# A change to a kernel

A Trainium2 kernel in raw Bass. Each change is traced through the code before it is run; then its result is given, and at the end why.

## The inputs

From the reference program:

~~~python
kernel_name = 'mk_xattn_ffn_d4_seqx_r8_3d7530'
~~~

The reference program's inputs, by name, type and shape:

~~~text
x: float32 [64, 64, 128]
ctx_1024: float32 [64, 64, 128]
L0_xattn_Wq: float32 [128, 128]
L0_xattn_bq: float32 [128]
L0_xattn_Wk: float32 [128, 128]
L0_xattn_bk: float32 [128]
L0_xattn_Wv: float32 [128, 128]
L0_xattn_bv: float32 [128]
L0_xattn_Wo: float32 [128, 128]
L0_xattn_bo: float32 [128]
L0_ffn_router_w: float32 [8, 128]
L0_ffn_expert_w1: float32 [8, 512, 128]
L0_ffn_expert_b1: float32 [8, 512]
L0_ffn_expert_w2: float32 [8, 128, 512]
L0_ffn_expert_b2: float32 [8, 128]
L1_xattn_Wq: float32 [128, 128]
L1_xattn_bq: float32 [128]
L1_xattn_Wk: float32 [128, 128]
L1_xattn_bk: float32 [128]
L1_xattn_Wv: float32 [128, 128]
L1_xattn_bv: float32 [128]
L1_xattn_Wo: float32 [128, 128]
L1_xattn_bo: float32 [128]
L1_ffn_router_w: float32 [16, 128]
L1_ffn_router_b: float32 [16]
L1_ffn_w1: float32 [16, 128, 512]
L1_ffn_b1: float32 [16, 512]
L1_ffn_w2: float32 [16, 512, 128]
L1_ffn_b2: float32 [16, 128]
L2_xattn_igate_w: float32 [8, 384]
L2_xattn_igate_b: float32 [8]
L2_xattn_fgate_w: float32 [8, 384]
L2_xattn_fgate_b: float32 [8]
L2_xattn_out_w: float32 [128]
L2_ffn_Wr: float32 [8, 128]
L2_ffn_W1: float32 [8, 128, 512]
L2_ffn_b1: float32 [8, 512]
L2_ffn_W2: float32 [8, 512, 128]
L2_ffn_b2: float32 [8, 128]
L2_ffn_fw1: float32 [128, 512]
L2_ffn_fb1: float32 [512]
L2_ffn_fw2: float32 [512, 128]
L2_ffn_fb2: float32 [128]
L3_xattn_Wq: float32 [128, 128]
L3_xattn_bq: float32 [128]
L3_xattn_Wk: float32 [128, 128]
L3_xattn_bk: float32 [128]
L3_xattn_Wv: float32 [128, 128]
L3_xattn_bv: float32 [128]
L3_xattn_Wo: float32 [128, 128]
L3_xattn_bo: float32 [128]
L3_ffn_w1: float32 [512, 128]
L3_ffn_conv_w: float32 [512, 1, 3]
L3_ffn_conv_b: float32 [512]
L3_ffn_w2: float32 [128, 512]
~~~

## The kernel

This version passes the check below. Parts that the changes do not touch are left out, as marked.

~~~python
import numpy as np
from contextlib import ExitStack
import concourse.bass as bass
from concourse import mybir
FP32 = mybir.dt.float32
BF16 = mybir.dt.bfloat16
F16 = mybir.dt.float16
I32 = mybir.dt.int32
U32 = mybir.dt.uint32
ALU = mybir.AluOpType
ACT = mybir.ActivationFunctionType
AX = mybir.AxisListType
B, S, C = 64, 64, 128
TOK = B * S
P = 128
TILES = TOK // P
GT = 4
GROUP = GT * P
NG = TILES // GT
PAIRS = GT
LN_EPS = 1e-5
FF = 512
FK = FF // P
# ... lines 24 to 26 left out
        self.engine, self.sem, self.n = engine, sem, 0
# ... lines 28 to 35 left out
class Kit:
    def __init__(self, nc, A, ctx):
# ... lines 38 to 43 left out
        self.normed = nc.dram_tensor("normed_rows", (TOK, C), FP32, kind="Internal").ap()
# ... lines 45 to 47 left out
        self.ident = sb("identity", [P, P])
# ... lines 49 to 57 left out
def scoped(nc, stack, tag):
    sb = lambda name, shape, dt=FP32: stack.enter_context(nc.sbuf_tensor(f"{tag}_{name}", shape, dt))
    ps = lambda name, shape, dt=FP32: stack.enter_context(nc.psum_tensor(f"{tag}_{name}", shape, dt))
# ... lines 61 to 66 left out
    def sem(name):
        taken.append(nc.alloc_semaphore(name=f"{tag}_{name}"))
        return taken[-1]
# ... lines 70 to 83 left out
class Inputs:
    def __init__(self, kit, sem):
        self.kit, self.ident_in, self.loaded = kit, sem("ident_in"), sem("loaded")
        self.x_in = [sem(f"x_in{g}") for g in range(NG)]
    def load_x(self, sp, groups):
        x = self.kit.A["x"].rearrange("(t p) c -> p t c", p=P)
        for g in groups:
            sp.dma_start(self.kit.X[:, g * GT:(g + 1) * GT, :], x[:, g * GT:(g + 1) * GT, :]).then_inc(self.x_in[g], 16)
    def load_constants(self, sp):
        kit, A = self.kit, self.kit.A
# ... lines 94 to 98 left out
        kit, nc = self.kit, self.kit.nc
# ... lines 100 to 102 left out
class Fetched:
    RING = 2 * GT
    def __init__(self, kit, tag, sb, sem):
        self.kit, self.nc, self.rows_there = kit, kit.nc, MOES[tag].tiles * P
        self.rows = sb("rows", [P, self.RING, TOP_K, C])
        self.halved, self.added = sem("halved"), sem("added")
        self.here = [sem(f"here{i}") for i in range(self.RING)]
    def fetch(self, pool, f):
        slot = f % self.RING
        if f >= self.RING:
            pool.wait_ge(self.added, (f - self.RING) // 2 + 1)
# ... lines 114 to 117 left out
    def add(self, v, pair):
        X = self.kit.X
        for k in range(TOP_K):
            for f in (2 * pair, 2 * pair + 1):
                slot = f % self.RING
                if k == 0:
                    v.wait_ge(self.here[slot], 16 * TOP_K * (f // self.RING + 1))
                ins = self.nc.vector.scalar_tensor_tensor(X[:, f, :], self.rows[:, slot, k, :], self.kit.gate[:, k, f:f + 1], X[:, f, :], ALU.mult, ALU.add)
            if k == 0:
                ins.then_inc(self.halved, 1)
                v.wait_ge(self.halved, pair + 1)
        ins.then_inc(self.added, 1)
def mha(kit, tag, experts=None, ahead=None, ternary=None):
    nc, A = kit.nc, kit.A
    H, DH = 16, C // 16
# ... lines 133 to 139 stand in the diff
        W = {n: sb(n, [C, C]) for n in ("Wq", "Wk", "Wv", "Wo")}
        bias = {n: sb(n, [C, 1]) for n in ("bq", "bk", "bv")}
        bo = sb("bo", [P, C])
        cT = [sb(f"cT{i}", [C, GROUP]) for i in range(2)]
        stats, mv, var, rstd, shift = sb("stats", [P, GT, 6]), sb("mv", [P, GT, 2]), sb("var", [P, GT]), sb("rstd", [P, GT]), sb("shift", [P, GT])
        xn, xnT = sb("xn", [P, GT, C]), sb("xnT", [C, GROUP])
        QT, KT = [sb(f"QT{i}", [C, GROUP]) for i in range(2)], [sb(f"KT{i}", [C, GROUP]) for i in range(2)]
        Km, V2 = [sb(f"Km{i}", [C, NB, HH, S]) for i in range(2)], sb("V2", [P, V_RING * NB, HP, VW])
        D, PT = [sb(f"D{i}", [P, H * S]) for i in range(2)], sb("PT", [P, H * S])
        mx, rs = sb("mx", [P, 2, H]), sb("rs", [P, 2, HP, 2])
        O, OT = [sb(f"O{i}", [P, HP, 2, DH]) for i in range(2)], sb("OT", [C, P])
        ysb = [sb(f"ysb{i}", [P, C]) for i in range(2)]
# ... lines 152 to 158 stand in the diff
        s_ps, mx_ready, d_ready, t_ps, pT_ready, o_ps, rs_ready, o_ready, oT_ps, oT_ready, y_ps, y_out, y_added = (
            sem(n) for n in "s_ps mx_ready d_ready t_ps pT_ready o_ps rs_ready o_ready oT_ps oT_ready y_ps y_out y_added".split())
        X = kit.X
        results = Fetched(kit, experts, sb, sem) if experts else None
        inputs = None if experts else Inputs(kit, sem)
        weights = TernaryWeights(kit, *ternary, sb, sem) if ternary else None
        WEIGH_AT = GT
# ... lines 166 to 171 stand in the diff
            if inputs:
                inputs.load_x(sp, range(1))
            def context(g):
                s = g % 2
# ... lines 176 to 178 left out
            def keys(g):
                s = g % 2
                if g < 2:
                    sp.wait_ge(keys_blank[g], 1)
# ... lines 183 to 199 stand in the diff
                    inputs.load_constants(sp)
                if ahead and 2 <= g < 2 + PARTS:
                    load_experts(kit, sp, ahead, g - 2, PARTS)
            sp.wait_ge(rest_in, 16 * 6)
# ... lines 204 to 206 left out
        def _(pool):
            def roots(g):
                pool.wait_ge(var_ready, g + 1)
                if g >= 1:
                    pool.wait_ge(xn_ready, g)
                nc.gpsimd.tensor_tensor(rstd[:, :], var[:, :], kit.minus_half[:, :], ALU.pow).then_inc(rstd_ready, 1)
            def add_bias(g):
                pool.wait_ge(rest_in, 16 * 6)
                pool.wait_ge(xn_ready, g + 1)
                x = X[:, g * GT:(g + 1) * GT, :]
                nc.gpsimd.tensor_tensor(x, x, bo[:, :].unsqueeze(1).to_broadcast([P, GT, C]), ALU.add).then_inc(bo_added, 1)
            def add_y(j):
                pool.wait_ge(bo_added, j // GT + 1)
# ... lines 220 to 234 stand in the diff
                    add_y(n - 3)
                if inputs and n == 2 * GT:
                    inputs.lay_out(pool)
                if weights and 0 <= n - WEIGH_AT < weights.SPLIT:
                    weights.split_bias(pool, n - WEIGH_AT)
        @block.scalar
        def _(act):
            def copy_y(j):
# ... lines 243 to 245 left out
                nc.scalar.activation(ysb[j % 2][:, :], p_y[:, P:P + C], ACT.Copy).then_inc(y_out, 1)
            def exponential(j, h):
# ... lines 248 to 250 left out
                nc.scalar.activation(PT[:, h * 512:(h + 1) * 512], p_t[:, :], ACT.Exp, scale=SCALE).then_inc(pT_ready, 1)
            def turned(j):
                act.wait_ge(oT_ps, j + 1)
                if j >= 1:
                    act.wait_ge(y_ps, j)
                nc.scalar.activation(OT[:, :], p_y[:, 0:P], ACT.Identity, bias=bias["bv"][:, :]).then_inc(oT_ready, 1)
# ... lines 257 to 263 stand in the diff
                    act.wait_ge(v_blank, 3)
                act.wait_ge(v_ps, g + 1)
                if g >= V_RING:
                    act.wait_ge(o_ps, GT * (g - V_RING) + GT)
                slots = V2[:, g % V_RING * NB:(g % V_RING + 1) * NB].rearrange("p (t e) i c -> p t e i c", e=2)
                for e in range(2):
                    for a in range(2):
# ... lines 271 to 293 stand in the diff
                act.dma_start(W[n][:, :], A[f"{tag}_{n}"]).then_inc(rest_in, 16)
            for n in ("bq", "bv"):
                act.dma_start(bias[n][:, :], A[f"{tag}_{n}"].rearrange("(c a) -> c a", a=1)).then_inc(rest_in, 16)
            act.dma_start(bo[:, :], A[f"{tag}_bo"].rearrange("(a c) -> a c", a=1).to_broadcast([P, C])).then_inc(rest_in, 16)
            if weights:
                weights.load(act)
            act.wait_ge(k_in, 16 * 2)
# ... lines 301 to 323 stand in the diff
            by_head = lambda j: p_s[j % 2][:, :].rearrange("p (h k) -> p h k", k=S)
            def largest(j):
                v.wait_ge(s_ps, j + 1)
                nc.vector.tensor_reduce(mx[:, j % 2, :], by_head(j), AX.X, ALU.max).then_inc(mx_ready, 1)
            def subtract(j):
# ... lines 329 to 331 left out
                nc.vector.tensor_tensor(D[j % 2][:, :].rearrange("p (h k) -> p h k", k=S), by_head(j),
                                        mx[:, j % 2, :].unsqueeze(2).to_broadcast([P, H, S]), ALU.subtract).then_inc(d_ready, 1)
            def inverse_sums(j):
                v.wait_ge(o_ps, j + 1)
                nc.vector.reciprocal(rs[:, j % 2, :, :], po[:, :, 2 * DH:VW]).then_inc(rs_ready, 1)
            def weighted(j):
# ... lines 338 to 340 left out
                nc.vector.tensor_tensor(O[j % 2][:, :, :, :], po[:, :, 0:2 * DH].rearrange("p i (a c) -> p i a c", c=DH),
                                        rs[:, j % 2, :, :].unsqueeze(3).to_broadcast([P, HP, 2, DH]), ALU.mult).then_inc(o_ready, 1)
            def statistics(g):
                if inputs:
                    v.wait_ge(inputs.x_in[g], 16)
                else:
                    v.wait_ge(results.added, 2 * g + 2)
# ... lines 348 to 351 left out
                if g >= 1:
                    v.wait_ge(shift_ready, g)
# ... lines 354 to 360 left out
            def shifts(g):
                v.wait_ge(rstd_ready, g + 1)
                if g >= 1:
                    v.wait_ge(xn_ready, g)
                nc.vector.scalar_tensor_tensor(shift[:, :], mv[:, :, 0], -1.0, rstd[:, :], ALU.mult, ALU.mult).then_inc(shift_ready, 1)
            def blank_keys(i):
                nc.vector.memset(Km[i][:, :, :, :], 0.0).then_inc(keys_blank[i], 1)
            if inputs:
                nc.vector.memset(kit.minus_half[:, :], -0.5)
            else:
                blank_keys(0)
            nc.vector.memset(V2[:, :, :, :], 0.0).then_inc(v_blank, 1)
            v.wait_ge(v_blank, 1)
# ... lines 374 to 381 stand in the diff
                    inverse_sums(n - 1)
                if weights and n == WEIGH_AT + weights.SUMMED:
                    weights.mean(v, p_o)
                if tile(n + 1):
# ... lines 386 to 400 stand in the diff
        def _(pe):
# ... lines 402 to 408 stand in the diff
                for b in range(2):
                    for r in range(2):
                        half = slice(r * S, (r + 1) * S)
                        ins = nc.tensor.matmul(p_s[j % 2][b * S:(b + 1) * S, r * 512:(r + 1) * 512], QT[g % 2][half, t * P + b * S:t * P + (b + 1) * S],
                                               Km[g % 2][half, t * 2 + b], start=True, stop=True)
                ins.then_inc(s_ps, 1)
            def weigh(j):
                g, t = j // GT, j % GT
                if t == 0:
                    pe.wait_ge(v_ready, g + 1)
                if j >= 1:
                    pe.wait_ge(o_ready, j)
                if weights and j + 1 == WEIGH_AT + weights.SUMMED:
                    weights.total(pe, p_o)
                for h in range(2):
                    pe.wait_ge(pT_ready, 2 * j + h + 1)
                    for i in range(4 * h, 4 * h + 4):
                        for b in range(2):
                            ins = nc.tensor.matmul(p_o[b * S:(b + 1) * S, i * VW:(i + 1) * VW], PT[:, i * P + b * S:i * P + (b + 1) * S],
                                                   V2[:, g % V_RING * NB + t * 2 + b, i, :], start=True, stop=True)
                ins.then_inc(o_ps, 1)
            def output(j):
                pe.wait_ge(oT_ready, j + 1)
                nc.tensor.matmul(p_y[:, P:P + C], OT[:, :], W["Wo"][:, :], start=True, stop=True).then_inc(y_ps, 1)
            def turn(j, h):
# ... lines 434 to 436 left out
                for i in range(4):
                    ins = nc.tensor.transpose(p_t[:, i * P:(i + 1) * P], D[j % 2][:, (4 * h + i) * P:(4 * h + i + 1) * P], kit.ident[:, :])
                ins.then_inc(t_ps, 1)
            def turn_back(j):
                pe.wait_ge(o_ready, j + 1)
                if j >= 1:
                    pe.wait_ge(y_out, j)
# ... lines 444 to 450 stand in the diff
                if g == 0:
                    pe.wait_ge(rest_in, 16 * 6)
                pe.wait_ge(kT_ready, g + 1)
                for t in range(GT):
                    ins = nc.tensor.matmul(p_j[:, t * C:(t + 1) * C], cT[g % 2][:, t * P:(t + 1) * P], W["Wv"][:, :], start=True, stop=True)
                ins.then_inc(v_ps, 1)
# ... lines 457 to 470 stand in the diff
                    scores(n + 1)
                if tile(n - 1):
# ... lines 473 to 490 stand in the diff
    def __init__(self, routed, cap, fallback, gates):
        self.routed, self.cap, self.fallback, self.gates = routed, cap, fallback, gates
        self.experts = routed + fallback
        most = TOK * TOP_K // P + self.experts - 1
# ... lines 495 to 504 left out
        kit.W1, kit.W2 = sb("w1", [C, E, FF]), sb("w2", [P, E, FK, C])
        kit.B1, kit.B2 = sb("b1", [P, E, FK]), sb("b2", [P, E, C])
        mix()
        moe(kit, tag)
def load_experts(kit, engine, tag, part=0, parts=1):
    A, E = kit.A, MOES[tag].experts
    some = slice(part * E // parts, (part + 1) * E // parts)
# ... lines 512 to 518 left out
def moe(kit, tag):
    nc = kit.nc
    with ExitStack() as st:
# ... lines 522 to 525 left out
        r.kept, r.weight, r.spread, r.spill = sb("kept", [P, 2, TILES]), sb("weight", [P, 2, TILES]), sb("spread", [P, TILES, MOES[tag].routed]), sb("spill", [P, TILES])
# ... lines 527 to 539 left out
def router(kit, tag, r):
    nc, A, m = kit.nc, kit.A, MOES[tag]
    E = m.routed
    with ExitStack() as st:
        sb, ps, sem = scoped(nc, st, tag + "_r")
# ... lines 545 to 549 left out
        xn, xnT = sb("xn", [P, TILES, C]), [sb(f"xnT{i}", [C, GROUP]) for i in range(2)]
        top_i = sb("top_i", [P, TILES, 8], U32)
        p_x, p_l = [ps(f"p_x{i}", [P, GROUP]) for i in range(2)], [ps(f"p_l{i}", [P, 512]) for i in range(2)]
        weights, halves_set, dve, var_ready, rstd_ready, shift_ready = (
            sem(n) for n in "weights halves_set dve var_ready rstd_ready shift_ready".split())
        xn_ready, xT_ps, xnT_ready, logits_ps, lg_read, topped, kept = (
            sem(n) for n in "xn_ready xT_ps xnT_ready logits_ps lg_read topped kept".split())
# ... lines 557 to 561 left out
        part = lambda q: slice(q * PART, (q + 1) * PART)
        @block.sync
        def _(sp):
            sp.dma_start(wr[:, :], A[f"{tag}_router_w"]).then_inc(weights, 16)
            sp.dma_start(br[:, :], A[f"{tag}_router_b"].rearrange("(a c) -> a c", a=1).to_broadcast([P, E])).then_inc(weights, 16)
            for g in range(NG):
                sp.wait_ge(xn_ready, g + 1)
                sp.dma_start(kit.normed[g * GROUP:(g + 1) * GROUP, :].rearrange("(t p) c -> p t c", p=P), xn[:, g * GT:(g + 1) * GT, :]).then_inc(kept, 16)
            sp.wait_ge(kept, 16 * NG)
# ... lines 571 to 578 left out
        def _(pe):
            pe.wait_ge(weights, N_WEIGHTS)
            for g in range(NG + 1):
                if g < NG:
                    pe.wait_ge(xn_ready, g + 1)
                    if g >= 2:
                        pe.wait_ge(xnT_ready, g - 1)
                    for j in range(GT):
                        ins = nc.tensor.transpose(p_x[g % 2][:, j * P:(j + 1) * P], xn[:, g * GT + j, :], kit.ident[:, :])
                    ins.then_inc(xT_ps, 1)
                if g >= 1:
                    t = (g - 1) % 2
                    pe.wait_ge(xnT_ready, g)
                    if g >= 3:
                        pe.wait_ge(lg_read, g - 2)
                    for j in range(GT):
                        ins = nc.tensor.matmul(p_l[t][:, j * E:(j + 1) * E], xnT[t][:, j * P:(j + 1) * P], wr[:, :], start=True, stop=True)
                    ins.then_inc(logits_ps, 1)
        @block.scalar
        def _(act):
            for g in range(NG + 1):
                if g < NG:
                    act.wait_ge(shift_ready, g * GT // PART + 1)
                    for t in range(g * GT, (g + 1) * GT):
                        ins = nc.scalar.activation(xn[:, t, :], X[:, t, :], ACT.Identity, bias=shift[:, t:t + 1], scale=rstd[:, t:t + 1])
                    ins.then_inc(xn_ready, 1)
                if g >= 1:
                    t = (g - 1) % 2
                    act.wait_ge(xT_ps, g)
                    if g >= 3:
                        act.wait_ge(logits_ps, g - 2)
                    nc.scalar.activation(xnT[t][:, :], p_x[t][:, :], ACT.Copy).then_inc(xnT_ready, 1)
        @block.vector
        def _(v):
            def center(q):
                v.wait_ge(rstd_ready, q + 1)
                nc.vector.scalar_tensor_tensor(shift[:, part(q)], mv[:, part(q), 0], -1.0, rstd[:, part(q)], ALU.mult, ALU.mult).then_inc(shift_ready, 1)
# ... lines 616 to 634 left out
            for g in range(NG):
                tiles = slice(g * GT, (g + 1) * GT)
# ... lines 637 to 645 left out
            index(NG - 1).then_inc(topped, 1)
            v.wait_ge(topped, 2 * NG)
            nc.vector.tensor_copy(r.chosen[:, :, :], top_i[:, :, 0:TOP_K]).then_inc(topped, 1)
            v.wait_ge(topped, 2 * NG + 1)
def plan(kit, tag, r):
    nc, m = kit.nc, MOES[tag]
    E, R, T = m.experts, m.routed, TILES
    with ExitStack() as st:
        sb, ps, sem = scoped(nc, st, tag + "_p")
# ... lines 655 to 658 left out
        ex, pr, kp, open_ = r.spread, r.weight, r.kept, r.open
        sl, over = sb("sl", [P, 2, T]), sb("over", [P, T])
        at = [pos, tot]
# ... lines 662 to 667 left out
        dve, counted, exps, asked = sem("dve"), sem("counted"), sem("exps"), sem("asked")
# ... lines 669 to 676 left out
        def _(pe):
            for n in range(ROUNDS):
                pe.wait_ge(asked, n + 1)
# ... lines 680 to 684 left out
        def _(v):
# ... lines 686 to 706 left out
            if not m.fallback:
                tt(both[:, :, :], M[0][:, :, :], M[1][:, :, :], ALU.add).then_inc(asked, 1)
# ... lines 709 to 717 left out
            else:
                c.step(tt(row[:, 0:R, :], M[0][:, 0:R, :], M[1][:, 0:R, :], ALU.add))
                for e in range(E):
                    if e < R:
                        tt(both[:, e, :], row[:, e, :], open_[:, :], ALU.mult).then_inc(asked, 1)
                    else:
                        ts(both[:, e, :], open_[:, :], -1.0, 1.0, ALU.mult, ALU.add).then_inc(asked, 1)
# ... lines 725 to 747 left out
            for k in range(TOP_K):
                c.done(nc.vector.tensor_reduce(kp[:, k, :], M[k][:, :, :].rearrange("p e t -> p t e"), AX.X, ALU.add))
                c.done(tt(at[k][:, :, :], M[k][:, :, :], row[:, :, :], ALU.mult))
            c.sync()
            for k in range(TOP_K):
                c.done(nc.vector.tensor_reduce(sl[:, k, :], at[k][:, :, :].rearrange("p e t -> p t e"), AX.X, ALU.add))
# ... lines 754 to 767 left out
def gates(kit, tag, r, v, done):
# ... lines 769 to 771 left out
    ex, pr, kp, open_, es, den = r.spread, r.weight, r.kept, r.open, r.sum, r.den
# ... lines 773 to 798 left out
def list_tokens(kit, tag, r):
    nc, T = kit.nc, MOES[tag].tiles
    Q = GT * TOP_K
    with ExitStack() as st:
        sb, ps, sem = scoped(nc, st, tag + "_l")
# ... lines 804 to 809 left out
        def _(v):
            for n in range(NG):
# ... lines 812 to 821 left out
            v.wait_ge(summed, NG)
# ... lines 823 to 825 left out
        def _(pe):
            for n in range(NG):
                pe.wait_ge(rows_ready, n + 1)
                pe.wait_ge(tokens_ready, n + 1)
                for q in range(Q):
                    ins = nc.tensor.matmul(p_rows[:, 0:T], at_row[n % 2][:, :, q], token_at[n % 2][:, :, q],
                                           start=(n == 0 and q == 0), stop=(n == NG - 1 and q == Q - 1))
                ins.then_inc(summed, 1)
def run_experts(kit, tag, r):
    nc, m = kit.nc, MOES[tag]
    T, D = m.tiles, 4
    with ExitStack() as st:
        sb, ps, sem = scoped(nc, st, tag + "_e")
# ... lines 839 to 848 left out
        def experts_of(engine, first, n):
            inside = [i for i in range(first, first + n) if 0 <= i < T] if isinstance(first, int) else None
            tiles = r.tile_expert[0:1, bass.ds(first, n)] if inside is None else r.tile_expert[0:1, inside[0]:inside[-1] + 1]
            _, found = nc.values_load_multi_w_load_instructions(
                tiles, engines=[engine.engine], min_val=0, max_val=m.experts - 1,
                skip_runtime_bounds_check_because="a count of experts held to at most the last one when it is made")
# ... lines 855 to 889 left out
        def _(act):
            act.wait_ge(*experts)
            def step(n, s, expert, u, live, after):
                if live(n + 3):
                    if after(n + 3, D):
                        act.wait_ge(h_ps, n)
                    nc.scalar.activation(w1[(s + 3) % D][:, :], kit.W1[:, bass.ds(expert[u], 1), :].squeeze(1), ACT.Copy).then_inc(w1_ready, 1)
# ... lines 897 to 924 left out
        def _(pe):
            pe.wait_ge(*experts)
            def step(n, s, expert, u, live, after):
# ... lines 928 to 935 left out
                if live(n + 2):
# ... lines 937 to 939 left out
                    nc.tensor.transpose(p_x[s % 2][:, 0:P], xin[:, (s + 2) % D, :], kit.ident[:, :]).then_inc(x_ps, 1)
# ... lines 941 to 949 left out
class Results:
    def __init__(self, kit, tag, sb, sem):
        self.kit, self.nc, self.rows_there = kit, kit.nc, MOES[tag].tiles * P
        self.rows, self.where = ([sb(f"{n}{i}", shape, dt) for i in range(2)] for n, shape, dt in (
            ("rows", [P, GT, TOP_K, C], FP32), ("where", [P, GT, TOP_K], I32)))
        self.staged, self.halved, self.added = sem("staged"), sem("halved"), sem("added")
# ... lines 956 to 958 left out
    def add(self, v, g, s, live):
        nc, X = self.nc, self.kit.X
        for k in range(TOP_K):
            for j in range(GT):
                if k == 0:
                    v.wait_ge(self.here[s][j], 16 * (g - s) + 32)
                t = bass.ds(g * GT + j, 1)
                x = X[:, t, :].squeeze(1)
                ins = nc.vector.scalar_tensor_tensor(x, self.rows[s][:, j, k, :], self.kit.gate[:, k, t], x, ALU.mult, ALU.add)
            if k == 0:
                ins.then_inc(self.halved, 1)
                v.wait_ge(self.halved, g + 1)
        ins.then_inc(self.added, 1)
        v.wait_ge(self.added, g + 1)
        if live(g + 2):
            self.stage(g + 2, s)
        self.kit.passed(v)
    def fetch(self, pool, g, s, after):
        pool.wait_ge(self.staged, g + 1)
        if after(g, 2):
            pool.wait_ge(self.added, g - 1)
# ... lines 980 to 985 left out
def attention(kit, tag, experts, ahead):
    nc, A = kit.nc, kit.A
    SCALE = C ** -0.5
    NB = GROUP // S
    with ExitStack() as st:
        sb, ps, sem = scoped(nc, st, tag)
        w = {n: sb(n, [C, C]) for n in ("Wq", "Wk", "Wv", "Wo")}
        bias = {n: sb(n, [C, 1]) for n in ("bq", "bk", "bv")}
# ... lines 994 to 996 left out
        xn = [sb(f"xn{i}", [P, GT, C]) for i in range(2)]
        xnT = sb("xnT", [C, TOK])
        QT, KT, V = ([sb(f"{n}{i}", shape) for i in range(2)] for n, shape in (("QT", [C, GROUP]), ("KT", [C, GROUP]), ("V", [S, NB * C])))
# ... lines 1000 to 1003 left out
        kv_in, rest_in, dve, var_ready, std_ready, rstd_ready = (sem(n) for n in ("kv_in", "rest_in", "dve", "var_ready", "std_ready", "rstd_ready"))
# ... lines 1005 to 1010 left out
        results = Results(kit, experts, sb, sem)
# ... lines 1012 to 1016 left out
        def _(sp):
            for n in ("Wk", "Wv"):
                sp.dma_start(w[n][:, :], A[f"{tag}_{n}"]).then_inc(kv_in, 16)
            for n in ("Wq", "Wo"):
                sp.dma_start(w[n][:, :], A[f"{tag}_{n}"]).then_inc(rest_in, 16)
            for n in bias:
                sp.dma_start(bias[n][:, :], A[f"{tag}_{n}"].rearrange("(c a) -> c a", a=1)).then_inc(rest_in, 16)
            sp.wait_ge(bo_cleared, 1)
            sp.dma_start(bo[0:1, :], A[f"{tag}_bo"].rearrange("(a c) -> a c", a=1)).then_inc(rest_in, 16)
# ... lines 1026 to 1040 left out
        def _(act):
            act.wait_ge(rest_in, 96)
            LOADS = (0, 1, 4, 5, 6, 7)
            def step(n, s, live, after):
# ... lines 1045 to 1055 left out
                if live(n):
# ... lines 1057 to 1059 left out
                    nc.scalar.activation(V[s][:, :], p_v[0:S, :], ACT.Copy).then_inc(v_ready, 1)
                if live(n + 1):
                    act.wait_ge(xT_ps, n + 2)
                    nc.scalar.activation(xnT[:, group(n + 1)], p_x[:, :], ACT.Copy).then_inc(xnT_ready, 1)
                if live(n - 1):
                    act.wait_ge(t_ps, n)
                    nc.scalar.activation(PT[:, :], p_st[0:S, :], ACT.Copy).then_inc(pT_ready, 1)
                if live(n + 1):
                    act.wait_ge(q_ps, n + 2)
                    if after(n + 1, 2):
                        act.wait_ge(s_ps, n)
                    nc.scalar.activation(QT[t][:, :], p_q[:, :], ACT.Identity, bias=bias["bq"][:, :]).then_inc(qT_ready, 1)
            run(act, step)
        @block.vector
        def _(v):
# ... lines 1075 to 1079 left out
            v.wait_ge(rest_in, 96)
            tt, ts = nc.vector.tensor_tensor, nc.vector.tensor_scalar
            def step(n, s, live, after):
# ... lines 1083 to 1104 left out
                if live(n):
# ... lines 1106 to 1108 left out
                    ts(KT[s][:, :], p_k[:, :], bias["bk"][:, :], None, ALU.add).then_inc(kT_ready, 1)
# ... lines 1110 to 1116 left out
                if live(n - 2):
# ... lines 1118 to 1120 left out
                    nc.vector.scalar_tensor_tensor(aT[:, :], p_a[:, :], bias["bv"][:, :], xnT[:, group(m)], ALU.add, ALU.add).then_inc(a_ready, 1)
                if live(n + 2):
# ... lines 1123 to 1125 left out
                    if after(n + 2, 2):
                        v.wait_ge(xT_ps, n + 1)
                    for j in range(GT):
                        ins = ts(xn[s][:, j, :], x(j), mv[:, j, 0:1], rstd[:, j:j + 1], ALU.subtract, ALU.mult)
                    ins.then_inc(xn_ready, 1)
# ... lines 1131 to 1137 left out
        def _(pe):
            pe.sem_inc(y_ps, 1)
            pe.wait_ge(rest_in, 96)
            pe.wait_ge(kv_in, 32)
            def step(n, s, live, after):
                t = 1 - s
                if live(n - 1):
                    pe.wait_ge(qT_ready, n)
                    pe.wait_ge(kT_ready, n)
# ... lines 1147 to 1154 left out
                if live(n):
                    pe.wait_ge(ctx_in[s], 8 * (n - s) + 16)
                    if after(n, 1):
                        pe.wait_ge(kT_ready, n)
                    nc.tensor.matmul(p_k[:, :], w["Wk"][:, :], cT[s][:, :], start=True, stop=True).then_inc(k_ps, 1)
                    if after(n, 1):
                        pe.wait_ge(v_ready, n)
# ... lines 1162 to 1165 left out
                if live(n - 2):
                    m = n - 2
                    pe.wait_ge(v_ready, m + 1)
# ... lines 1169 to 1174 left out
                if live(n + 1):
                    pe.wait_ge(xn_ready, n + 2)
                    if after(n + 1, 1):
                        pe.wait_ge(xnT_ready, n + 1)
                    for j in range(GT):
                        ins = nc.tensor.transpose(p_x[:, j * P:(j + 1) * P], xn[t][:, j, :], kit.ident[:, :])
                    ins.then_inc(xT_ps, 1)
# ... lines 1182 to 1197 left out
                if live(n + 1):
                    pe.wait_ge(xnT_ready, n + 2)
                    if after(n + 1, 1):
                        pe.wait_ge(qT_ready, n + 1)
                    nc.tensor.matmul(p_q[:, :], w["Wq"][:, :], xnT[:, group(n + 1)], start=True, stop=True).then_inc(q_ps, 1)
            run(pe, step)
def mlstm(kit, tag, experts, ahead):
    nc, A = kit.nc, kit.A
    H, DH = 8, 16
    HH, HP = H // 2, H // 2
    VW = 2 * DH + 2
    NB = GROUP // S
    EPS = 1e-6
    FAR = 1e30
    HALVES, CHUNKS = 2, 8
    CHUNK = 2 * P
    ROWS = H * CHUNKS
# ... lines 1215 to 1217 left out
    with ExitStack() as st:
        sb, ps, sem = scoped(nc, st, tag)
# ... lines 1220 to 1225 left out
        QT, V2 = sb("QT", [C, TOK]), sb("V2", [P, B, HP, VW])
# ... lines 1227 to 1230 left out
        xn = [sb(f"xn{i}", [P, GT, C]) for i in range(2)]
        fg, ig, soft, cs, minus_g, minus_m = (sb(n, [P, CHUNK]) for n in "fg ig soft cs minus_g minus_m".split())
        low = soft
        Km, right = [sb(f"Km{i}", [C, NB, HH, S]) for i in range(2)], [sb(f"right{i}", [P, NB, HH, S]) for i in range(2)]
# ... lines 1235 to 1239 left out
        p_x, p_g, p_t, p_o = (ps(n, [P, 512]) for n in ("p_x", "p_g", "p_t", "p_o"))
# ... lines 1241 to 1245 left out
        keys_in, right_in = [sem(f"keys_in{i}") for i in range(2)], [sem(f"right_in{i}") for i in range(2)]
        stored = sem("stored")
        dve, var_ready, std_ready, shift_ready, xn_ready, xT_ps, qT_ready, v_made, g_ps, kv_done = (
            sem(n) for n in "dve var_ready std_ready shift_ready xn_ready xT_ps qT_ready v_made g_ps kv_done".split())
        fi_ready, abs_ready, exp_ready, log_ready, chained, low_ready, low_ps, en_exp, en_ready = (
            sem(n) for n in "fi_ready abs_ready exp_ready log_ready chained low_ready low_ps en_exp en_ready".split())
        d_ps, s_ps, e_ready, c_ready, t_ps, cT_ready, o_ps, sums_ready, normed, cen_ready, sq_ready, hv_ready, root_ready, hr_ready, scaled, halves_set, last_scaled, y_added = (
            sem(n) for n in "d_ps s_ps e_ready c_ready t_ps cT_ready o_ps sums_ready normed cen_ready sq_ready hv_ready root_ready hr_ready scaled halves_set last_scaled y_added".split())
        X = kit.X
        results = Fetched(kit, experts, sb, sem)
# ... lines 1256 to 1261 left out
        def _(sp):
# ... lines 1263 to 1277 left out
            def keys(g):
# ... lines 1279 to 1281 left out
                for i in range(H):
                    q = slice(i * DH, (i + 1) * DH)
                    sp.dma_start(Km[s][q, :, i % HH, :], A["ctxT"][q, g * GROUP:(g + 1) * GROUP].rearrange("c (b t) -> c b t", t=S)).then_inc(keys_in[s], 16)
            def forgets(g):
# ... lines 1286 to 1289 left out
                for r in range(2):
                    sp.dma_start(right[s][r * S:r * S + HH, :, :, :].rearrange("p b h t -> p (b h t)"),
                                 spread_g[f, r * HH:(r + 1) * HH, j:j + GT].rearrange("h j b i t -> h (j b i t)")).then_inc(right_in[s], 16)
                    sp.dma_start(left[s][r * S + HH:r * S + H, :], rows_m[f, r * HH:(r + 1) * HH, j * P:(j + GT) * P]).then_inc(right_in[s], 16)
            def store(f):
# ... lines 1295 to 1297 left out
                for h in range(H):
                    at = f * ROWS + h * CHUNKS
                    sp.dma_start(spread_g[f, h, :, :, h % HH, :].rearrange("(c u) b t -> c (u b) t", u=2),
                                 minus_g[at:at + CHUNKS, :].rearrange("c (q t) -> c q t", t=S)).then_inc(stored, 16)
                sp.wait_ge(chained, CHAIN * f + 4)
                sp.dma_start(rows_m[f].rearrange("h (c x) -> (h c) x", x=CHUNK), minus_m[rows(f), :]).then_inc(stored, 16)
                sp.wait_ge(stored, 16 * (H + 1) * (f + 1))
            for g in range(2):
                context(g)
            for f in range(HALVES):
                sp.dma_start(spread_g[f].rearrange("h j b i t -> (h j b) (i t)"), A["zeros"].to_broadcast([H * CHUNKS * 4, HH * S])).then_inc(blank, 16)
# ... lines 1309 to 1343 left out
        def _(act):
# ... lines 1345 to 1399 left out
            def turned(j):
# ... lines 1401 to 1430 left out
        def _(v):
# ... lines 1432 to 1509 left out
            def normalise(k):
                f = k // CHUNKS
                at = 0
                def own(ins):
# ... lines 1514 to 1529 left out
            def spread(k):
# ... lines 1531 to 1576 left out
        def _(pe):
# ... lines 1578 to 1612 left out
            def scores(j):
# ... lines 1614 to 1619 left out
                at = lambda p, b, r: p[b * S:(b + 1) * S, r * 512:r * 512 + HH * S]
                half = lambda r: slice(r * S, (r + 1) * S)
# ... lines 1622 to 1672 left out
        self.kit, self.tag, self.q = kit, tag, q
# ... lines 1674 to 1754 left out
        mha(kit, attn, experts, ternary=(ffn, q))
        quantised_ffn(kit, ffn, q, out)
def quantised_ffn(kit, tag, q, out):
    nc, A = kit.nc, kit.A
    TAPS, ROUND = q.TAPS, q.ROUND
    with ExitStack() as st:
        sb, ps, sem = scoped(nc, st, tag + "_m")
        stats, mv, var = sb("stats", [P, GT, 6]), sb("mv", [P, GT, 2]), sb("var", [P, GT])
        rstd, shift = [sb(f"rstd{i}", [P, GT]) for i in range(2)], [sb(f"shift{i}", [P, GT]) for i in range(2)]
        xn, xq = ([sb(f"{n}{i}", [P, GT, C]) for i in range(2)] for n in ("xn", "xq"))
# ... lines 1765 to 1773 left out
        p_t = [ps(f"p_t{i}", [P, 2 * FF], BF16) for i in range(2)]
        p_y = [ps(f"p_y{i}", [P, 512]) for i in range(2)]
        set_up, dve, max_ready, stored = (sem(n) for n in "set_up dve max_ready stored".split())
        sums, var_ready, rstd_ready, shift_ready, xn_ready, scale_ready, rounded, xq_ready, xT_ps, xT_ready = (
            sem(n) for n in "sums var_ready rstd_ready shift_ready xn_ready scale_ready rounded xq_ready xT_ps xT_ready".split())
        h_ps, s_ready, scaled, hq_ready, hT_ps, hT_ready, y_ps, y_added = (
# ... lines 1780 to 1784 left out
        def group_at(n, lead):
            return (n + lead) // GT if (n + lead) % GT == 0 and 0 <= n + lead < TILES else None
# ... lines 1787 to 1804 left out
        def _(v):
            tt, ts, stt = nc.vector.tensor_tensor, nc.vector.tensor_scalar, nc.vector.scalar_tensor_tensor
            DVE_STEPS = 2
            def spread(g):
# ... lines 1809 to 1851 left out
            def add(j):
                v.wait_ge(y_ps, j + 1)
                v.wait_ge(scaled, j + 1)
                x = X[:, j, :]
                stt(x, p_y[j % 2][:, 0:C], y_scale[:, j:j + 1], x, ALU.mult, ALU.add).then_inc(y_added, 1)
# ... lines 1857 to 1871 left out
        def _(act):
# ... lines 1873 to 1887 left out
            def turned(g):
# ... lines 1889 to 1963 left out
        kit = Kit(nc, A, ctx)
# ... lines 1965 to 1970 left out
def arrays_for(inputs):
# ... lines 1972 to 1989 left out
    bias = lambda b: np.ascontiguousarray(b.reshape(-1, FK, P).transpose(2, 0, 1))
# ... lines 1991 to 2034 left out
~~~

## The check

Each version is built for the chip and then run in the instruction-level simulator with its race detector on. The run must end, and the outputs must be finite and agree with the reference within bounds. A version can fail by a data race, a semaphore race, a deadlock, NaN or inf, wrong values, a read of memory that it has not written, or a refusal by the build. The simulator fills memory that was never written with NaN and refuses most reads of bytes that still belong to an earlier tile.

## Change 1, to the kernel above

~~~diff
--- before.py
+++ after.py
@@ -133,7 +133,7 @@
     HH, HP, VW = H // 2, H // 2, 2 * DH + 2
     NB, V_RING, PARTS = GROUP // S, 3, 4
     SCALE = DH ** -0.5
-    FETCH = 11
+    FETCH = 13
     FIRST, LAST = -FETCH, TILES + 3
     with ExitStack() as st:
         sb, ps, sem = scoped(nc, st, tag)
@@ -152,7 +152,7 @@
         p_s = [ps(f"p_s{i}", [P, H * S]) for i in range(2)]
         p_j, p_t, p_o, p_y = (ps(n, [P, 512]) for n in ("p_j", "p_t", "p_o", "p_y"))
         k_in, rest_in, v_blank = sem("k_in"), sem("rest_in"), sem("v_blank")
-        keys_blank = [sem(f"keys_blank{i}") for i in range(2)]
+        keys_blank, first_keys_in = [sem(f"keys_blank{i}") for i in range(2)], sem("first_keys_in")
         ctx_in, keys_in = [sem(f"ctx_in{i}") for i in range(2)], [sem(f"keys_in{i}") for i in range(2)]
         dve, var_ready, rstd_ready, shift_ready, xn_ready, xT_ps, xnT_ready, q_ps, qT_ready, k_ps, kT_ready, v_ps, v_ready, bo_added = (
             sem(n) for n in "dve var_ready rstd_ready shift_ready xn_ready xT_ps xnT_ready q_ps qT_ready k_ps kT_ready v_ps v_ready bo_added".split())
@@ -166,6 +166,19 @@
         block = st.enter_context(nc.Block())
         tile = lambda j: 0 <= j < TILES
         group_at = lambda n, lead: (n + lead) // GT if (n + lead) % GT == 0 and 0 <= (n + lead) // GT < NG else None
+        def rows_at(g):
+            at = GT * g
+            if g == 0:
+                return dict(added=(-10, -9), spread=-8, rooted=GT - FETCH, centred=-6, scaled=(-5, -5), turned=-4, asked=-3)
+            if results and g == 1:
+                return dict(added=(-1, 0), spread=0, rooted=0, centred=1, scaled=(1, 1), turned=2, asked=2)
+            if results and g == 2:
+                return dict(added=(1, 2), spread=2, rooted=3, centred=4, scaled=(4, 4), turned=at - 3, asked=at - 2)
+            return dict(added=(at - 10, at - 9), spread=at - 8, rooted=at - 7, centred=at - 6, scaled=(at - 6, at - 5), turned=at - 3, asked=at - 2)
+        due = lambda n, what: [g for g in range(NG) if rows_at(g)[what] == n]
+        due_half = lambda n, what, i: [g for g in range(NG) if rows_at(g)[what][i] == n]
+        BY_POOL = 5 if inputs else 0
+        keys_there = lambda g: 16 * (H * (g // 2 + 1) - (0 if g % 2 else BY_POOL))
         @block.sync
         def _(sp):
             column = lambda n: A[f"{tag}_{n}"].rearrange("(c a) -> c a", a=1)
@@ -183,17 +196,21 @@
                 sp.wait_ge(kT_ready, g + 1)
                 if g >= 2:
                     sp.wait_ge(s_ps, GT * (g - 2) + GT)
-                for h in range(H):
+                for h in range(BY_POOL if g == 0 else 0, H):
                     own = slice(h * DH, (h + 1) * DH)
                     sp.dma_start(Km[s][own, :, h % HH, :], KT[s][own, :].rearrange("c (b s) -> c b s", s=S)).then_inc(keys_in[s], 16)
             context(0)
             sp.dma_start(W["Wk"][:, :], A[f"{tag}_Wk"]).then_inc(k_in, 16)
             sp.dma_start(bias["bk"][:, :], column("bk")).then_inc(k_in, 16)
+            if inputs:
+                inputs.load_x(sp, range(1, 2))
             context(1)
+            if inputs:
+                inputs.load_x(sp, range(2, 3))
             for g in range(NG):
                 keys(g)
                 if inputs and g == 0:
-                    inputs.load_x(sp, range(1, NG))
+                    inputs.load_x(sp, range(3, NG))
                 if g + 2 < NG:
                     context(g + 2)
                 if inputs and g == 1:
@@ -220,15 +237,20 @@
                 pool.wait_ge(y_out, j + 1)
                 nc.gpsimd.tensor_tensor(X[:, j, :], X[:, j, :], ysb[j % 2][:, :], ALU.add).then_inc(y_added, 1)
             if inputs:
-                for i in range(2):
-                    nc.gpsimd.memset(Km[i][:, :, :, :], 0.0).then_inc(keys_blank[i], 1)
+                nc.gpsimd.memset(Km[0][:, :, :, :], 0.0).then_inc(keys_blank[0], 1)
             for n in range(FIRST, LAST):
                 if results and tile(n + FETCH):
                     results.fetch(pool, n + FETCH)
-                if n + FETCH == GT:
-                    roots(0)
-                if (g := group_at(n, 5)):
+                if inputs and n == 1 - GT:
+                    nc.gpsimd.memset(Km[1][:, :, :, :], 0.0).then_inc(keys_blank[1], 1)
+                for g in due(n, "rooted"):
                     roots(g)
+                if inputs and n == -GT:
+                    pool.wait_ge(kT_ready, 1)
+                    pool.wait_ge(keys_blank[0], 1)
+                    for h in range(BY_POOL):
+                        own = slice(h * DH, (h + 1) * DH)
+                        pool.dma_start(Km[0][own, :, h % HH, :], KT[0][own, :].rearrange("c (b s) -> c b s", s=S)).then_inc(first_keys_in, 16)
                 if (g := group_at(n, 3)) is not None:
                     add_bias(g)
                 if tile(n - 3):
@@ -257,7 +279,7 @@
             def keys(g):
                 act.wait_ge(k_ps, g + 1)
                 if g >= 2:
-                    act.wait_ge(keys_in[g % 2], 16 * H * (g // 2))
+                    act.wait_ge(keys_in[g % 2], keys_there(g - 2))
                 nc.scalar.activation(KT[g % 2][:, :], p_j[:, :], ACT.Identity, bias=bias["bk"][:, :]).then_inc(kT_ready, 1)
             def values(g):
                 if g == 0:
@@ -271,23 +293,25 @@
                         ins = nc.scalar.activation(slots[a * S:(a + 1) * S, :, e, :, a * DH:(a + 1) * DH],
                                                    p_j[e * S:(e + 1) * S, :].rearrange("p (t i c) -> p t i c", t=GT, c=2 * DH)[:, :, :, a * DH:(a + 1) * DH], ACT.Copy)
                 ins.then_inc(v_ready, 1)
-            def normalised(g):
-                act.wait_ge(shift_ready, g + 1)
-                if g >= 1:
-                    act.wait_ge(xT_ps, g)
-                for j in range(GT):
+            def normalised(g, half):
+                if half == 0:
+                    act.wait_ge(shift_ready, g + 1)
+                    if g >= 1:
+                        act.wait_ge(xT_ps, g)
+                for j in range(half * GT // 2, (half + 1) * GT // 2):
                     ins = nc.scalar.activation(xn[:, j, :], X[:, g * GT + j, :], ACT.Identity, bias=shift[:, j:j + 1], scale=rstd[:, j:j + 1])
-                ins.then_inc(xn_ready, 1)
+                if half == 1:
+                    ins.then_inc(xn_ready, 1)
             def rows_turned(g):
                 act.wait_ge(xT_ps, g + 1)
                 if g >= 1:
                     act.wait_ge(q_ps, g)
-                nc.scalar.activation(xnT[:, :], p_j[:, :], ACT.Copy).then_inc(xnT_ready, 1)
+                nc.scalar.activation(xnT[:, :], (p_j if g else p_t)[:, :], ACT.Copy).then_inc(xnT_ready, 1)
             def queries(g):
                 act.wait_ge(q_ps, g + 1)
                 if g >= 2:
                     act.wait_ge(s_ps, GT * (g - 2) + GT)
-                nc.scalar.activation(QT[g % 2][:, :], p_j[:, :], ACT.Identity, bias=bias["bq"][:, :]).then_inc(qT_ready, 1)
+                nc.scalar.activation(QT[g % 2][:, :], (p_j if g else p_o)[:, :], ACT.Identity, bias=bias["bq"][:, :]).then_inc(qT_ready, 1)
             if inputs:
                 act.dma_start(kit.ident[:, :], A["ident"]).then_inc(inputs.ident_in, 16)
             for n in ("Wv", "Wq", "Wo"):
@@ -301,23 +325,29 @@
             for n in range(FIRST, LAST):
                 if tile(n - 3):
                     copy_y(n - 3)
+                for g in due(n, "turned"):
+                    if rows_at(g)["asked"] == n:
+                        rows_turned(g)
                 if tile(n):
                     exponential(n, 0)
+                for g in due(n, "asked"):
+                    if g == 0:
+                        act.wait_ge(rest_in, 16 * 6)
+                    queries(g)
                 if tile(n - 2):
                     turned(n - 2)
                 if (g := group_at(n, 5)) is not None:
                     keys(g)
-                if (g := group_at(n, 3)) is not None:
-                    rows_turned(g)
-                if (g := group_at(n, 2)) is not None:
-                    if g == 0:
-                        act.wait_ge(rest_in, 16 * 6)
-                    queries(g)
+                for g in due(n, "turned"):
+                    if rows_at(g)["asked"] != n:
+                        rows_turned(g)
                 if tile(n):
                     exponential(n, 1)
                 if (g := group_at(n, 4)) is not None:
                     values(g)
-                    normalised(g)
+                for half in range(2):
+                    for g in due_half(n, "scaled", half):
+                        normalised(g, half)
         @block.vector
         def _(v):
             po = p_o[:, 0:HP * VW].rearrange("p (i c) -> p i c", c=VW)
@@ -374,8 +404,6 @@
             nc.vector.memset(V2[0:S, :, :, 2 * DH:2 * DH + 1], 1.0).then_inc(v_blank, 1)
             nc.vector.memset(V2[S:P, :, :, 2 * DH + 1:VW], 1.0).then_inc(v_blank, 1)
             for n in range(FIRST, LAST):
-                if (g := group_at(n, 4)) is not None:
-                    shifts(g)
                 if tile(n + 1):
                     largest(n + 1)
                 if tile(n - 1):
@@ -386,15 +414,16 @@
                     subtract(n + 1)
                 if tile(n - 1):
                     weighted(n - 1)
+                for g in due(n, "centred"):
+                    shifts(g)
                 if results:
-                    if (g := group_at(n, 8)) is not None:
-                        results.add(v, 2 * g)
-                    if (g := group_at(n, 7)) is not None:
-                        results.add(v, 2 * g + 1)
-                if (g := group_at(n, 6)) is not None:
+                    if n == -1 - GT:
+                        blank_keys(1)
+                    for half in (1, 0):
+                        for g in due_half(n, "added", half):
+                            results.add(v, 2 * g + half)
+                for g in due(n, "spread"):
                     statistics(g)
-                if results and n == 1 - GT:
-                    blank_keys(1)
                 if weights and 0 <= n - WEIGH_AT < weights.STEPS:
                     weights.ternarise(v, n - WEIGH_AT)
         @block.tensor
@@ -402,7 +431,9 @@
             def scores(j):
                 g, t = j // GT, j % GT
                 if t == 0:
-                    pe.wait_ge(keys_in[g % 2], 16 * H * (g // 2 + 1))
+                    if BY_POOL and g == 0:
+                        pe.wait_ge(first_keys_in, 16 * BY_POOL)
+                    pe.wait_ge(keys_in[g % 2], keys_there(g))
                     pe.wait_ge(qT_ready, g + 1)
                 if j >= 2:
                     pe.wait_ge(d_ready, j - 1)
@@ -444,7 +475,9 @@
                 nc.tensor.transpose(p_y[:, 0:P], O[j % 2][:, :, :, :].rearrange("p i a c -> p (i a c)"), kit.ident[:, :]).then_inc(oT_ps, 1)
             def keys(g):
                 pe.wait_ge(ctx_in[g % 2], 16 * (g // 2 + 1))
-                if g >= 1:
+                if g == 1:
+                    pe.wait_ge(v_ready, 1)
+                if g >= 2:
                     pe.wait_ge(qT_ready, g)
                 nc.tensor.matmul(p_j[:, :], W["Wk"][:, :], cT[g % 2][:, :], start=True, stop=True).then_inc(k_ps, 1)
             def values(g):
@@ -457,14 +490,15 @@
             def turn_rows(g):
                 if g == 0 and inputs:
                     pe.wait_ge(inputs.ident_in, 16)
-                pe.wait_ge(v_ready, g + 1)
+                if g >= 1:
+                    pe.wait_ge(v_ready, g + 1)
                 pe.wait_ge(xn_ready, g + 1)
                 for j in range(GT):
-                    ins = nc.tensor.transpose(p_j[:, j * P:(j + 1) * P], xn[:, j, :], kit.ident[:, :])
+                    ins = nc.tensor.transpose((p_j if g else p_t)[:, j * P:(j + 1) * P], xn[:, j, :], kit.ident[:, :])
                 ins.then_inc(xT_ps, 1)
             def queries(g):
                 pe.wait_ge(xnT_ready, g + 1)
-                nc.tensor.matmul(p_j[:, :], W["Wq"][:, :], xnT[:, :], start=True, stop=True).then_inc(q_ps, 1)
+                nc.tensor.matmul((p_j if g else p_o)[:, :], W["Wq"][:, :], xnT[:, :], start=True, stop=True).then_inc(q_ps, 1)
             pe.wait_ge(k_in, 16 * 2)
             for n in range(FIRST, LAST):
                 if tile(n + 1):
@@ -473,18 +507,22 @@
                     weigh(n - 1)
                 if tile(n - 3):
                     output(n - 3)
+                for g in due(n, "turned"):
+                    if rows_at(g)["asked"] == n:
+                        turn_rows(g)
                 if tile(n):
                     turn(n, 0)
+                for g in due(n, "asked"):
+                    queries(g)
                 if tile(n - 2):
                     turn_back(n - 2)
                 if (g := group_at(n, 5)) is not None:
                     keys(g)
                 if (g := group_at(n, 4)) is not None:
                     values(g)
-                if (g := group_at(n, 3)) is not None:
-                    turn_rows(g)
-                if (g := group_at(n, 2)) is not None:
-                    queries(g)
+                for g in due(n, "turned"):
+                    if rows_at(g)["asked"] != n:
+                        turn_rows(g)
                 if tile(n):
                     turn(n, 1)
 class Moe:
~~~

### Trace

1. Hunks in order.
   - `FETCH` goes 11 to 13, so `FIRST` is -13.
   - New semaphore `first_keys_in`.
   - New tables `rows_at`, `due`, `due_half`, `BY_POOL`, `keys_there`.
   - SP `keys(0)` starts at head `BY_POOL`; the `load_x` calls are split 1, 2, 3 to 7.
   - Pool: the `Km[1]` memset moves to n=-3, `roots` follows `rooted`, and five DMAs into `Km[0]` are added at n=-4.
   - ACT: `keys` waits on `keys_there(g - 2)`; `normalised` is halved; group 0 reads `p_t` and `p_o`; order changes.
   - DVE: `shifts`, `add`, `statistics` and `blank_keys(1)` move.
   - PE: `scores` waits change; `keys(1)` waits `v_ready`; `turn_rows(0)` writes `p_t`; `queries(0)` writes `p_o`; order changes.

2. Tables, with GT=4, TILES=32, NG=8. Group 0: adds -10 and -9, spread -8, rooted -9, centred -6, scaled -5, turned -4, asked -3. Input version, g=1: spread -4, rooted -3, centred -2, scaled (-2,-1), turned 1, asked 2. Results version, g=1: adds -1 and 0, spread 0, rooted 0, centred 1, scaled (1,1), turned 2, asked 2; g=2: adds 1 and 2, spread 2, rooted 3, centred 4, scaled (4,4), turned 5, asked 6; g=3: adds 2 and 3, spread 4, rooted 5, centred 6. Last g=7 (at=28): turned 25, asked 26, inside LAST=35. Every group appears once per event.

3. Do the pool DMAs write the same bytes as SP or as a memset still running? Pool takes heads 0 to 4, partitions 0 to 39; SP takes `range(5, 16)`, partitions 40 to 127. The pool queue waits `keys_blank[0]` for 1 and `kT_ready` for 1, and SP `keys(0)` waits on the same two. A plain fp32 to fp32 copy is legal from GpSimd. No overlap.

4. Are the counts right? `keys_in[0]` gets 11*16=176 from g=0, and `keys_there(0)`=16*(16-5)=176. After g=2 it holds 176+256=432=16*(32-5). `keys_in[1]` gets 256 and `keys_there(1)`=256. With `results`, `BY_POOL` is 0 and the old counts return. The wait for 176 cannot be met by g=2 increments, since those DMAs need `kT_ready` 3, which ACT gives only after its own wait for 176. `first_keys_in` reaches 80, and PE waits 80.

5. ACT `keys(2)` overwrites `KT[0]` and waits only for 176 on `keys_in[0]`. Could a pool DMA still be reading `KT[0]`? ACT also waits `k_ps` 3. PE issues `keys(2)` at n=3, after `scores(0)` at n=-1 did `pe.wait_ge(first_keys_in, 16 * BY_POOL)`. That chain orders the five reads before the write. SP rewrites `Km[0]` only after `s_ps` 4, itself behind that wait.

6. `p_j`: with group 0 off it, who guards each writer? `keys(0)` is first. `values(0)` waits `kT_ready` 1. `keys(1)` waits `v_ready` 1, the last ACT read of `p_j` for group 0. `values(1)` waits `kT_ready` 2, `turn_rows(1)` waits `v_ready` 2, `queries(1)` waits `xnT_ready` 2, and `keys(2)` waits `qT_ready` 2. Each read finishes before the next write.

7. `p_t`: ACT reads it in `rows_turned(0)`. The next PE write is `turn(0,0)` at n=0; its printed waits are left out, but `queries(0)` at n=-3 on the same queue already waited `xnT_ready` 1. `p_o`: ACT reads it in `queries(0)`; the next write is `weigh(0)` at n=1, behind `scores(0)`, which waited `qT_ready` 1. Both temporary banks are released by these waits. All writes use fresh groups, and the later reads of `po` cover columns that `weigh` wrote.

8. Is `W["Wq"]` present for `queries(0)`? PE `values(0)` at n=-4 waits `rest_in` 96. ACT waits 96 before using `bq`. `ident_in` is waited before the first transpose. The data is there.

9. `xn`, `rstd`, `shift`: half 0 of group g waits `xT_ps` g, which also covers half 1 on the same queue. `xn_ready` rises only at half 1, on a FIFO engine, so `add_bias(g)`, which waits g+1, cannot alter X under either half. `roots(g)` and `shifts(g)` wait `xn_ready` g. `statistics(g)` waits `shift_ready` g, which follows the reads of `mv` and, through `rstd_ready`, of `var`.

10. Does the input prologue cycle? PE n=-5 `keys(0)`; ACT n=-5 `keys(0)` then both halves, needing `shift_ready` 1 from DVE n=-6 and `rstd_ready` 1 from pool n=-9, which needs DVE n=-8 only. At n=-4 ACT puts `rows_turned(0)` before `values(0)` while PE puts `values(0)` before `turn_rows(0)`. PE `values(0)` needs `kT_ready` 1 and `turn_rows(0)` needs `xn_ready` 1, both from n=-5, and they use different banks. Pool at n=-4 needs `kT_ready` 1, then memsets `Km[1]` and runs `roots(1)`; SP `keys(1)` needs that memset. No circle. Loads for groups 1 and 2 precede SP's first wait on `kT_ready`, and `statistics(3)` is at n=4, well behind `keys(0)`.

11. Results version, ring of 8: fetch f is issued at n=f-13. Fetches 0 to 3 go out by n=-10, before `roots(0)` at -9, so pairs 0 and 1 can be added. Fetch 8 at -5 needs added 1; fetch 12 at -1 needs 3 (pair 2, DVE n=-1); fetch 14 at 1 needs 4 (pair 3, n=0); fetch 16 at 3 needs 5 (pair 4, n=1); fetch 20 at 7 needs 7 (pair 6, n=2). Pair order at n=2: `for half in (1, 0)` gives pair 5 then pair 6, as `halved` requires.

12. Results version, g=1 around n=0 to 2. Pool n=0 `roots(1)` waits `var_ready` 2 from DVE n=0, which needs `s_ps` 2 from PE n=0. DVE n=1 `shifts(1)` comes after `weighted(0)`, needing PE `weigh(0)` and ACT n=0. ACT n=1 normalises, letting pool `add_bias(1)` run. At n=2 both PE and ACT go turn rows, first half, queries: `turn_rows(1)`, `turn(2,0)`, `queries(1)` against `rows_turned(1)`, `exponential(2,0)`, `queries(1)`. `scores(4)` at n=3 finds `qT_ready` 2. `statistics(3)` and `shifts(2)` meet at n=4 with shifts first, as `shift_ready` 3 demands. `blank_keys(1)` at n=-5 precedes SP `keys(1)`. The order is acyclic.

13. Weighing: no fault was found. The riskiest new access is the pool DMA reading `KT[0]` without a direct ACT wait; PE's `first_keys_in` wait ahead of `keys(2)` closes it. The residual doubt is in left-out lines inside `turn`, `statistics` and `fetch`. The forecast is a pass.

Verdict before the run: it passes the check (chance of passing: 88 in 100).

### Result

The version passed the check. It also gave the right result on a Trainium2 chip.

## Why change 1 passed

A near version deadlocked:

~~~text
DeadlockException: Deadlock detected!
simulate(): machine quiescent with 16 timeline(s) still parked — deadlock:
  core 0 I-15479: parked on SemWait { wait: SyncWait { sync_type: semaphore, id: 123, ant_name: Some("L3_xattn_v_ps"), wait_mode: sem_ge_imm, wait_value: Some(3), wait_reg: None }, receive_overhead_ns: 0 }
  core 0 I-15707: parked on SemWait { wait: SyncWait { sync_type: semaphore, id: 113, ant_name: Some("L3_xattn_var_ready"), wait_mode: sem_ge_imm, wait_value: Some(3), wait_reg: None }, receive_overhead_ns: 8 }
[cut]
~~~

From that version to this one:

~~~diff
--- before.py
+++ after.py
@@ -170,5 +170,5 @@
             at = GT * g
             if g == 0:
-                return dict(added=(-10, -9), spread=-8, rooted=-7, centred=-6, scaled=(-5, -5), turned=-4, asked=-3)
+                return dict(added=(-10, -9), spread=-8, rooted=GT - FETCH, centred=-6, scaled=(-5, -5), turned=-4, asked=-3)
             if results and g == 1:
                 return dict(added=(-1, 0), spread=0, rooted=0, centred=1, scaled=(1, 1), turned=2, asked=2)
@@ -420,5 +420,5 @@
                     if n == -1 - GT:
                         blank_keys(1)
-                    for half in range(2):
+                    for half in (1, 0):
                         for g in due_half(n, "added", half):
                             results.add(v, 2 * g + half)
~~~

The easiest place to break is the DVE queue at n=2 of the version with `results`. There `rows_at(2)` gives `added=(1, 2)` and `rows_at(3)` gives (2, 3), so pairs 5 and 6 fall due in one trip. `add` does `ins.then_inc(self.halved, 1)` and then `v.wait_ge(self.halved, pair + 1)`, a count that holds only if pairs run in rising order. `for half in (1, 0)` issues pair 5, then pair 6. This rule comes from the code.

With `for half in range(2)`, pair 6 comes first. After pairs 0 to 4 and its own increment, `halved` is 6; the wait needs 7, and pair 5 stands behind it on the same queue. DVE never reaches `statistics(2)`, so Pool's `roots(2)` parks on `var_ready` 3, as the message shows. `weighted(2)` at n=3 never runs either, so `o_ready` stops at 2. PE stops at `weigh(3)`, before `values(2)`, and `v_ps` stays at 2. The parked waiter for 3 is likely SP in `context(4)`, whose waits are left out. The printed part of the message does not name `halved`. Moving `rooted` from -7 to -9 plays no part: `statistics(0)` at -8 depends on no later Pool step.

The trace in hindsight. Step 11 decided it: "`for half in (1, 0)` gives pair 5 then pair 6, as `halved` requires". Recounted, pair 6 waits for 7 and pair 5 supplies the sixth increment. The near version's deadlock bears this out.

Step 7 noted the left-out waits in `turn` and rested on printed waits instead. Step 13 left doubt over `turn`, `statistics` and `fetch`. The simulator pass settles these for this check, and the stated chip run gave the right result. Step 11 did not spell out the failing count of 6 against 7.

To carry over. When a schedule table lets two groups' steps fall in one trip of a queue, list the steps of that trip in issue order. Check that each step waiting for its own index plus 1 on a shared counter comes after every lower index.
